# A change to a kernel

A Trainium2 kernel in raw Bass. Each change is traced through the code before it is run; then its result is given, and at the end why.

## The inputs

The reference program's inputs, by name, type and shape:

~~~text
dense_ctx: float32 [512, 16]
ids: int32 [512, 39]
tbl_0: float32 [1000, 16]
tbl_1: float32 [1250, 16]
tbl_2: float32 [1250, 16]
tbl_3: float32 [1250, 16]
tbl_4: float32 [12500, 16]
tbl_5: float32 [12500, 16]
tbl_6: float32 [125000, 16]
tbl_7: float32 [1000, 16]
tbl_8: float32 [1000, 16]
tbl_9: float32 [12500, 16]
tbl_10: float32 [125000, 16]
tbl_11: float32 [1000, 16]
tbl_12: float32 [1250, 16]
tbl_13: float32 [12500, 16]
tbl_14: float32 [1000, 16]
tbl_15: float32 [12500, 16]
tbl_16: float32 [1000, 16]
tbl_17: float32 [12500, 16]
tbl_18: float32 [12500, 16]
tbl_19: float32 [1000, 16]
tbl_20: float32 [125000, 16]
tbl_21: float32 [1000, 16]
tbl_22: float32 [12500, 16]
tbl_23: float32 [125000, 16]
tbl_24: float32 [1000, 16]
tbl_25: float32 [125000, 16]
tbl_26: float32 [12500, 16]
tbl_27: float32 [125000, 16]
tbl_28: float32 [125000, 16]
tbl_29: float32 [1250, 16]
tbl_30: float32 [125000, 16]
tbl_31: float32 [1000, 16]
tbl_32: float32 [1000, 16]
tbl_33: float32 [1000, 16]
tbl_34: float32 [12500, 16]
tbl_35: float32 [12500, 16]
tbl_36: float32 [125000, 16]
tbl_37: float32 [125000, 16]
tbl_38: float32 [12500, 16]
W_top1: float32 [400, 512]
b_top1: float32 [512]
W_top2: float32 [512, 256]
b_top2: float32 [256]
W_top3: float32 [256, 1]
L0_rec_f0: float32 [1521, 128]
L0_rec_f1: float32 [4992, 128]
L0_rec_f2: float32 [4992, 128]
~~~

## The kernel

This version passes the check below.

~~~python
from contextlib import ExitStack
import concourse.bass as bass
import numpy as np
from concourse import mybir
F32 = mybir.dt.float32
F32R = mybir.dt.float32r
I32 = mybir.dt.int32
ALU = mybir.AluOpType
ACT = mybir.ActivationFunctionType
AX_X = mybir.AxisListType.X
P = 128
BATCH = 512
FIELDS = 39
D = 16
MAPS = 128
CB = 32
CHUNKS = BATCH // CB
N = CB * D
SHIFTS = (FIELDS + 1) // 2
PER_TILE = 3
T0 = -(-SHIFTS // PER_TILE)
ROWS = PER_TILE * FIELDS
SB = 8
SUBS = CB // SB
FG = FIELDS + 1
H1, H2 = 512, 256
QUARTERS = BATCH // P
PER_QUARTER = CHUNKS // QUARTERS
AT_ONCE = P // CB
GATHERS = -(-FIELDS // AT_ONCE)
E_SLOTS = 3
AHEAD = 2 * GATHERS + 6
GATHERS_IN_SUB = [3, 3, 3, 1]
AGAIN = -(-(SHIFTS - 1) // AT_ONCE)
FIELDS_IN_ROW = FIELDS + AT_ONCE * AGAIN
WRITES = 3
PER_STRIP = 4
STRIPS = -(-FIELDS // PER_STRIP)
SLOTS = SUBS * STRIPS
Y_BANKS = 7
BY_ACT = ((0, 3, 5, 8),) * SUBS
BY_DVE = tuple(tuple(g for g in range(STRIPS) if g not in of_sub) for of_sub in BY_ACT)
PRODUCTS = 3
def strip_fields(g):
    return range(PER_STRIP * g, min(PER_STRIP * g + PER_STRIP, FIELDS))
def over_subs(count, u):
    return u // SUBS * sum(count(s) for s in range(SUBS)) + sum(count(s) for s in range(u % SUBS))
W1_PIECE = 8
W1_PIECES = -(-FIELDS // W1_PIECE)
Z_SLOTS = 3
DENSE_AT = 9
KEEP_DENSE_AT = 10
PRODUCT0_AT = [6, 9, 12, 15, 18, 21, 24]
LAYER0_AT = [12, 15, 18, 21, 24, 27, 30]
PRODUCT0_LATE_AT = [16, 18, 20, 22, 24, 26, 28]
LAYER0_LATE_AT = [22, 24, 26, 28, 30, 32, 34]
X1_HIGH_AT = 35
X1_LOW_AT = 36
SUM_X1_AT = 38
TURN_X0_AT = 6
KEEP_X0_T_AT = 8
DIAGONAL_AT = 20
LAYER2_AT = range(13, 21)
LAYER2_STEP = 5
KEEP_OUT1_AT = 12
KEEP_OUT2_AT = 21
TILES = 4
TILE_ROWS = P // TILES
TILE_B = SB // TILES
TILE_COLUMNS = TILE_B * FG
SUMS_AT = 9
LAST_SUMS_AT = 38
SUMS_OF = [(c, 0, SUBS) for c in range(CHUNKS - 1)] + [(CHUNKS - 1, 0, SUBS - 1), (CHUNKS - 1, SUBS - 1, SUBS)]
def sums_before(q):
    c, n = q // SLOTS, q % SLOTS
    return (c - 1 if c else 0) + (c > 0 and n >= SUMS_AT) + (c == CHUNKS - 1 and n >= LAST_SUMS_AT)
def slot_of_strip(q):
    return q + TILES * sums_before(q)
def slot_of_sums(e):
    if e == CHUNKS:
        return SLOTS * CHUNKS + TILES * e
    c, at = (e + 1, SUMS_AT) if e < CHUNKS - 1 else (CHUNKS - 1, LAST_SUMS_AT)
    return SLOTS * c + at + TILES * e
STRIP_IN = {slot_of_strip(q): q for q in range(SLOTS * CHUNKS)}
SUMS_IN = {slot_of_sums(e) + t: (e, t) for e in range(CHUNKS + 1) for t in range(TILES)}
def closes_quarter(c):
    return c > 0 and c % PER_QUARTER == 0
def w1_fields(i):
    return slice(W1_PIECE * i, min(W1_PIECE * i + W1_PIECE, FIELDS))
def build_program(nc, a):
    with ExitStack() as ctx:
        def sb(name, shape, dt=F32):
            return ctx.enter_context(nc.sbuf_tensor(name, shape, dt))
        def bank(name, shape, dt=F32):
            return ctx.enter_context(nc.psum_tensor(name, shape, dt))
        def sem(name):
            return ctx.enter_context(nc.semaphore(name))
        ident = sb("ident", [P, P])
        mask = sb("mask", [P, TILE_B])
        w0 = sb("w0", [ROWS, T0, MAPS])
        w1_hi = sb("w1_hi", [P, FIELDS, MAPS], F32R)
        w1_lo = sb("w1_lo", [P, FIELDS, MAPS], F32R)
        w2 = sb("w2", [P, FIELDS, MAPS])
        ids = sb("ids_sb", [P, CHUNKS + 1, GATHERS], I32)
        rows = sb("rows", [P, CHUNKS, GATHERS], I32)
        found = sb("found", [P, E_SLOTS, GATHERS, D])
        x0_thrice = sb("x0_thrice", [ROWS, 2, N])
        x0_once = sb("x0_once", [P, 2, N])
        shifted = sb("shifted", [P, T0, N])
        z0 = sb("z0", [ROWS, Z_SLOTS, N])
        x1_hi = sb("x1_hi", [MAPS, 2, N], F32R)
        x1_lo = sb("x1_lo", [MAPS, 2, N], F32R)
        x0_t = sb("x0_t", [P, 2, SUBS, FIELDS])
        x0_diag = sb("x0_diag", [P, SUBS, TILE_B, FG])
        first = sb("first", [P, 2, PER_STRIP, MAPS])
        scaled = sb("scaled", [P, 2, PER_STRIP, MAPS])
        added = sb("added", [P, 2, PER_STRIP, MAPS])
        product = sb("product", [P, PRODUCTS, PER_STRIP, MAPS])
        x2_t = sb("x2_t", [P, SUBS, MAPS])
        g_sum = sb("g_sum", [MAPS, FG, P])
        out0 = sb("out0", [MAPS, BATCH])
        out1 = sb("out1", [MAPS, BATCH])
        out2 = sb("out2", [MAPS, BATCH])
        dense = sb("dense_sb", [P, QUARTERS, D])
        dense_t = sb("dense_t", [P, BATCH])
        bias1 = sb("bias1", [P, H1 // P])
        bias2 = sb("bias2", [P, H2 // P])
        wt1 = sb("wt1", [P, 3, H1])
        wt1_dense = sb("wt1_dense", [P, H1])
        wt2 = sb("wt2", [P, H1 // P, H2])
        wt3 = sb("wt3", [P, H2 // P])
        w1_raw = g_sum[:, 0:FIELDS, :]
        w0_mirror = added[0:ROWS, :, :, :].rearrange("p u j m -> p (u j) m")[:, 0:T0, :]
        h1 = shifted[:, 0:H1 // P, :]
        h2 = product[:, 0:H2 // P, :, :].rearrange("p k j m -> p k (j m)")
        y = first[0:1, 0, :, :].rearrange("p j m -> p (j m)")
        strip = bank("strip", [P, Y_BANKS, PER_STRIP, MAPS])
        acc0 = bank("acc0", [MAPS, N])
        strip_flat = strip[:, :, :, :].rearrange("p y j m -> p y (j m)")
        x0_t_bank = [of.rearrange("p (s f) -> p s f", s=SUBS)
                     for of in (strip_flat[:, Y_BANKS - 1, :], acc0[:])]
        dense_bank = acc0[0:D, :]
        last_banks = [strip_flat[:, (slot_of_sums(CHUNKS) + t) % Y_BANKS, :] for t in range(TILES)]
        h1_bank = [acc0[:]] + [strip_flat[:, (slot_of_sums(CHUNKS) - 3 + m) % Y_BANKS, :] for m in range(3)]
        acc2 = [acc0[:, 0:P]] * (QUARTERS - 1) + [last_banks[0][:, 0:P]]
        h2_bank = [last_banks[1], last_banks[2]]
        y_bank = last_banks[3][0:1, :]
        ids_in = sem("ids_in")
        ident_in = sem("ident_in")
        mask_in = sem("mask_in")
        w0_in = sem("w0_in")
        w1_in = [sem(f"w1_in_{i}") for i in range(W1_PIECES)]
        w2_in = sem("w2_in")
        dense_in = sem("dense_in")
        dense_zeroed = sem("dense_zeroed")
        wt1_in = sem("wt1_in")
        wt2_in = sem("wt2_in")
        small_in = sem("small_in")
        rows_ready = sem("rows_ready")
        gathered = [sem(f"gathered_{e}") for e in range(E_SLOTS)]
        written = sem("written")
        thrice_in = [sem(f"thrice_in_{k}") for k in range(2)]
        once_in = [sem(f"once_in_{k}") for k in range(2)]
        shifted_in = [sem(f"shifted_in_{t}") for t in range(T0)]
        w0_ready = sem("w0_ready")
        w1_hi_ready = sem("w1_hi_ready")
        w1_lo_ready = sem("w1_lo_ready")
        mask_set = sem("mask_set")
        once_zeroed = sem("once_zeroed")
        dense_turned = sem("dense_turned")
        dense_kept = sem("dense_kept")
        z0_ready = sem("z0_ready")
        l0_step = sem("l0_step")
        x1_hi_ready = sem("x1_hi_ready")
        x1_lo_ready = sem("x1_lo_ready")
        out0_ready = sem("out0_ready")
        x0_t_turned = sem("x0_t_turned")
        x0_t_ready = sem("x0_t_ready")
        strip_ready = sem("strip_ready")
        scale_step = sem("scale_step")
        product_step = sem("product_step")
        add_step = sem("add_step")
        sum_step = sem("sum_step")
        x2_t_ready = sem("x2_t_ready")
        diag_ready = sem("diag_ready")
        g_ready = sem("g_ready")
        g_kept = sem("g_kept")
        out1_ready = sem("out1_ready")
        out2_done = sem("out2_done")
        out2_ready = sem("out2_ready")
        h1_done = sem("h1_done")
        h1_ready = sem("h1_ready")
        h2_done = sem("h2_done")
        h2_ready = sem("h2_ready")
        y_done = sem("y_done")
        y_ready = sem("y_ready")
        y_out = sem("y_out")
        def at_least(eng, s, value):
            if value > 0:
                eng.wait_ge(s, value)
        def scaled_before(u, g):
            return (over_subs(lambda s: sum(len(strip_fields(k)) for k in BY_DVE[s]), u)
                    + sum(len(strip_fields(k)) for k in BY_DVE[u % SUBS] if k < g))
        def products_before(u, g):
            return over_subs(lambda s: len(BY_ACT[s]), u) + sum(k < g for k in BY_ACT[u % SUBS])
        def adds_of(u):
            return len(BY_ACT[u % SUBS]) - 2
        def added_before(u):
            return over_subs(lambda s: adds_of(s) + 1, u)
        def product_slot(u, k):
            return over_subs(adds_of, u) + k
        def addition_of(m):
            u = max(u for u in range(SUBS * CHUNKS) if product_slot(u, 0) <= m and adds_of(u))
            return added_before(u) + m - product_slot(u, 0) + 1
        GATHERED = 16 * GATHERS
        WRITTEN = 16 * WRITES
        fields = nc.dram_tensor("x0_fields", (CHUNKS, FIELDS_IN_ROW, CB, D), F32, kind="Internal")
        def shifted_fields(c, shift, times, step):
            return bass.AP(fields, (c * FIELDS_IN_ROW + shift) * N, [[N, FIELDS], [step * N, times], [1, N]])
        def kept_of_quarter(quarter):
            return TILES * (PER_QUARTER * (quarter + 1) + (quarter == QUARTERS - 1))
        block = ctx.enter_context(nc.Block())
        @block.sync
        def _(sp):
            def write(c):
                e = c % E_SLOTS
                sp.wait_ge(gathered[e], GATHERED * (c // E_SLOTS + 1))
                for parts, begin, end, row in ((P, 0, GATHERS - 1, 0), (P - CB, GATHERS - 1, GATHERS, 0),
                                               (P, 0, AGAIN, FIELDS)):
                    row += AT_ONCE * begin
                    sp.dma_start(bass.AP(fields, (c * FIELDS_IN_ROW + row) * N,
                                         [[D, parts], [AT_ONCE * N, end - begin], [1, D]]),
                                 found[0:parts, e, begin:end, :]).then_inc(written, 16)
            def once(c):
                if c < 2:
                    sp.wait_ge(once_zeroed, 1)
                at_least(sp, x0_t_turned, c - 1)
                sp.dma_start(x0_once[0:FIELDS, c % 2, :], shifted_fields(c, 0, 1, 0)).then_inc(once_in[c % 2], 16)
            def read(c):
                sp.wait_ge(written, WRITTEN * (c + 1))
                at_least(sp, z0_ready, T0 * (c - 1))
                sp.dma_start(x0_thrice[:, c % 2, :], shifted_fields(c, 0, PER_TILE, 0)).then_inc(thrice_in[c % 2], 16)
                if c:
                    once(c)
                for t in range(T0):
                    at_least(sp, z0_ready, T0 * (c - 1) + t + 1 if c else 0)
                    sp.dma_start(shifted[0:ROWS, t, :],
                                 shifted_fields(c, PER_TILE * t, PER_TILE, 1)).then_inc(shifted_in[t], 16)
                    if c == 0 and t == 1:
                        once(c)
            sp.dma_start(ids[:], a["ids"]).then_inc(ids_in, 16)
            sp.dma_start(ident[:], a["ident"]).then_inc(ident_in, 16)
            sp.dma_start(mask[:], a["mask"]).then_inc(mask_in, 16)
            write(0)
            read(0)
            write(1)
            read(1)
            sp.dma_start(dense[:], a["dense_ctx"].rearrange("(t p) d -> p t d", p=P)).then_inc(dense_in, 16)
            sp.dma_start(w2[:], a["L0_rec_f2"]).then_inc(w2_in, 16)
            sp.dma_start(wt1[:], a["W_top1"][0:3 * MAPS, :].rearrange("(k p) n -> p k n", p=P)).then_inc(wt1_in, 16)
            sp.wait_ge(dense_zeroed, 2)
            sp.dma_start(wt1_dense[0:D, :], a["W_top1"][3 * MAPS:3 * MAPS + D, :]).then_inc(wt1_in, 16)
            sp.dma_start(wt2[:], a["W_top2"].rearrange("(k p) n -> p k n", p=P)).then_inc(wt2_in, 16)
            with nc.allow_non_contiguous_dma(reason="a few hundred words"):
                sp.dma_start(bias1[:], a["b_top1"].rearrange("(k p) -> p k", p=P)).then_inc(small_in, 16)
                sp.dma_start(bias2[:], a["b_top2"].rearrange("(k p) -> p k", p=P)).then_inc(small_in, 16)
                sp.dma_start(wt3[:], a["W_top3"].rearrange("(k p) o -> p (k o)", p=P)).then_inc(small_in, 16)
            for c in range(2, CHUNKS):
                write(c)
                read(c)
            sp.wait_ge(y_ready, 1)
            sp.dma_start(a["out"].rearrange("b o -> o b"), y).then_inc(y_out, 16)
            sp.wait_ge(y_out, 16)
        @block.gpsimd
        def _(pool):
            def gather(n):
                c, k = n // GATHERS, n % GATHERS
                if k == 0 and c >= E_SLOTS:
                    pool.wait_ge(written, WRITTEN * (c - E_SLOTS + 1))
                pool.indirect_dma_start(
                    out=found[:, c % E_SLOTS, k, :], out_offset=None, in_=a["tables"][:, :],
                    in_offset=bass.IndirectOffsetOnAxis(ap=rows[:, c, k:k + 1], axis=0),
                ).then_inc(gathered[c % E_SLOTS], 16)
            def add_product(u, k):
                pool.wait_ge(product_step, products_before(u, 0) + k + 3)
                if k:
                    pool.wait_ge(add_step, added_before(u) + k)
                pool.tensor_tensor(added[:, u % 2, :, :], added[:, u % 2, :, :],
                                   product[:, product_slot(u, k) % PRODUCTS, :, :], ALU.add).then_inc(add_step, 1)
            def add_scaled(u):
                pool.wait_ge(add_step, added_before(u) + adds_of(u))
                pool.wait_ge(scale_step, scaled_before(u + 1, 0))
                pool.tensor_tensor(added[:, u % 2, :, :], added[:, u % 2, :, :], scaled[:, u % 2, :, :],
                                   ALU.add).then_inc(add_step, 1)
                pool.wait_ge(add_step, added_before(u + 1))
                pool.tensor_tensor(added[:, u % 2, 0:2, :], added[:, u % 2, 0:2, :], added[:, u % 2, 2:4, :],
                                   ALU.add).then_inc(sum_step, 1)
                pool.wait_ge(sum_step, u + 1)
                at_least(pool, g_ready, u // SUBS)
                pool.tensor_tensor(x2_t[:, u % SUBS, :], added[:, u % 2, 0, :], added[:, u % 2, 1, :],
                                   ALU.add).then_inc(x2_t_ready, 1)
            def add_first_rows(begin, end):
                pool.tensor_tensor(rows[:, begin:end, :], ids[:, begin:end, :],
                                   ids[:, CHUNKS:CHUNKS + 1, :].to_broadcast([P, end - begin, GATHERS]),
                                   ALU.add).then_inc(rows_ready, 1)
            pool.wait_ge(ids_in, 16)
            add_first_rows(0, 1)
            pool.wait_ge(rows_ready, 1)
            gather(0)
            add_first_rows(1, CHUNKS)
            pool.wait_ge(rows_ready, 2)
            for n in range(1, AHEAD):
                gather(n)
            next_one = AHEAD
            for c in range(CHUNKS):
                for s in range(SUBS):
                    u = c * SUBS + s
                    left = min(GATHERS_IN_SUB[s], CHUNKS * GATHERS - next_one)
                    for k in range(adds_of(u)):
                        add_product(u, k)
                        if left:
                            gather(next_one)
                            next_one, left = next_one + 1, left - 1
                    add_scaled(u)
                    for _ in range(left):
                        gather(next_one)
                        next_one += 1
            assert next_one == CHUNKS * GATHERS
        @block.vector
        def _(dve):
            def products0(c, t):
                if t == 0:
                    dve.wait_ge(thrice_in[c % 2], 16 * (c // 2 + 1))
                dve.wait_ge(shifted_in[t], 16 * (c + 1))
                at_least(dve, l0_step, T0 * c + t - Z_SLOTS + 1)
                dve.tensor_tensor(z0[:, (T0 * c + t) % Z_SLOTS, :], shifted[0:ROWS, t, :],
                                  x0_thrice[:, c % 2, :], ALU.mult).then_inc(z0_ready, 1)
            def low_x1(c):
                at_least(dve, strip_ready, SLOTS * (c - 1))
                dve.wait_ge(x1_hi_ready, c + 1)
                dve.tensor_tensor(x1_lo[:, c % 2, :], acc0[:], x1_hi[:, c % 2, :].bitcast(F32),
                                  ALU.subtract).then_inc(x1_lo_ready, 1)
            def sum_x1(c):
                dve.tensor_reduce(out0[:, c * CB:c * CB + CB], acc0[:].rearrange("m (b d) -> m b d", d=D),
                                  AX_X, ALU.add).then_inc(out0_ready, 1)
            def diagonal(c):
                dve.wait_ge(x0_t_ready, c + 1)
                at_least(dve, g_ready, c)
                dve.tensor_tensor(
                    x0_diag[:, :, :, 0:FIELDS],
                    x0_t[:, c % 2, :, :].rearrange("p s (o f) -> p s o f", o=1).to_broadcast([P, SUBS, TILE_B, FIELDS]),
                    mask[:].rearrange("p (a b o) -> p a b o", a=1, o=1).to_broadcast([P, SUBS, TILE_B, FIELDS]),
                    ALU.mult).then_inc(diag_ready, 1)
            def scale(c, s, g):
                u = SUBS * c + s
                q = SLOTS * c + STRIPS * s + g
                if g == BY_DVE[s][0]:
                    if s == 0:
                        dve.wait_ge(x0_t_ready, c + 1)
                    at_least(dve, x2_t_ready, u - 1)
                    dve.wait_ge(product_step, products_before(u, 0) + 1)
                dve.wait_ge(strip_ready, q + 1)
                for j, f in enumerate(strip_fields(g)):
                    into = scaled[:, u % 2, j, :]
                    if g == BY_DVE[s][0]:
                        onto = first[:, u % 2, j, :]
                    else:
                        onto = into
                        dve.wait_ge(scale_step, scaled_before(u, g) + j - PER_STRIP + 1)
                    dve.scalar_tensor_tensor(into, strip[:, slot_of_strip(q) % Y_BANKS, j, :], x0_t[:, c % 2, s, f:f + 1], onto,
                                             ALU.mult, ALU.add).then_inc(scale_step, 1)
            dve.memset(x0_once[:], 0.0).then_inc(once_zeroed, 1)
            dve.memset(dense_t[:], 0.0).then_inc(dense_zeroed, 1)
            dve.memset(wt1_dense[:], 0.0).then_inc(dense_zeroed, 1)
            dve.wait_ge(mask_in, 16)
            dve.tensor_copy(x0_diag[:, :, :, FIELDS], mask[:].rearrange("p (o b) -> p o b", o=1)
                            .to_broadcast([P, SUBS, TILE_B])).then_inc(mask_set, 1)
            dve.wait_ge(w0_in, 32)
            dve.tensor_tensor(w0[:], w0[:], w0_mirror, ALU.add).then_inc(w0_ready, 1)
            def low_w1(i):
                of = w1_fields(i)
                dve.wait_ge(w1_hi_ready, i + 1)
                dve.tensor_tensor(w1_lo[:, of, :], w1_raw[:, of, :], w1_hi[:, of, :].bitcast(F32),
                                  ALU.subtract).then_inc(w1_lo_ready, 1)
            for i in range(W1_PIECES - 1):
                low_w1(i)
            for t in range(T0):
                products0(0, t)
            low_w1(W1_PIECES - 1)
            low_x1(0)
            sum_x1(0)
            for c in range(CHUNKS):
                for n in range(SLOTS):
                    s, g = n // STRIPS, n % STRIPS
                    if c + 1 < CHUNKS:
                        at = PRODUCT0_LATE_AT if closes_quarter(c) else PRODUCT0_AT
                        if n in at:
                            products0(c + 1, at.index(n))
                        if n == X1_LOW_AT:
                            low_x1(c + 1)
                        if n == SUM_X1_AT:
                            sum_x1(c + 1)
                    if n == DIAGONAL_AT:
                        diagonal(c)
                    if g in BY_DVE[s]:
                        scale(c, s, g)
        @block.scalar
        def _(act):
            def high_x1(c):
                at_least(act, strip_ready, SLOTS * (c - 1))
                act.wait_ge(l0_step, T0 * c + T0)
                act.copy(x1_hi[:, c % 2, :], acc0[:]).then_inc(x1_hi_ready, 1)
            def keep_x0_t(c):
                at_least(act, scale_step, scaled_before(SUBS * (c - 1), 0) if c else 0)
                at_least(act, diag_ready, c - 1)
                act.wait_ge(x0_t_turned, c + 1)
                act.copy(x0_t[:, c % 2, :, :], x0_t_bank[c > 0][:, :, 0:FIELDS]).then_inc(x0_t_ready, 1)
            def keep_g(e):
                c, begin, end = SUMS_OF[e]
                act.wait_ge(g_ready, e + 1)
                if begin == 0 and closes_quarter(c):
                    act.wait_ge(out1_ready, c // PER_QUARTER)
                    act.wait_ge(out2_done, c // PER_QUARTER)
                at = c % PER_QUARTER * CB
                kept = g_sum[:, :, at + SB * begin:at + SB * end].rearrange("g f (s t b) -> g t f s b", t=TILES, b=TILE_B)
                for t in range(TILES):
                    found_sums = strip_flat[:, (slot_of_sums(e) + t) % Y_BANKS, 0:TILE_COLUMNS * (end - begin)]
                    act.copy(kept[:, t, :, :, :], found_sums.rearrange("g (s b f) -> g f s b", b=TILE_B, f=FG)
                             ).then_inc(g_kept, 1)
            def keep_out1(quarter):
                act.wait_ge(g_kept, kept_of_quarter(quarter))
                act.copy(out1[:, P * quarter:P * quarter + P], g_sum[:, FIELDS, :]).then_inc(out1_ready, 1)
            def keep_out2(quarter):
                act.wait_ge(out2_done, quarter + 1)
                act.copy(out2[:, P * quarter:P * quarter + P], acc2[quarter]).then_inc(out2_ready, 1)
            def scale(c, s, g):
                u = SUBS * c + s
                q = SLOTS * c + STRIPS * s + g
                k = BY_ACT[s].index(g)
                if k == 0:
                    if s == 0:
                        act.wait_ge(x0_t_ready, c + 1)
                    at_least(act, scale_step, scaled_before(u - 2, 0) + PER_STRIP if u >= 2 else 0)
                    into = first[:, u % 2, :, :]
                elif k == 1:
                    at_least(act, x2_t_ready, u - 1)
                    into = added[:, u % 2, :, :]
                else:
                    m = product_slot(u, k - 2)
                    if m >= PRODUCTS:
                        act.wait_ge(add_step, addition_of(m - PRODUCTS))
                    into = product[:, m % PRODUCTS, :, :]
                act.wait_ge(strip_ready, q + 1)
                for j, f in enumerate(strip_fields(g)):
                    last = act.activation(into[:, j, :], strip[:, slot_of_strip(q) % Y_BANKS, j, :], ACT.Copy,
                                          scale=x0_t[:, c % 2, s, f:f + 1])
                last.then_inc(product_step, 1)
            act.dma_start(w0[:], a["w0_upper"]).then_inc(w0_in, 16)
            act.dma_start(w0_mirror, a["w0_lower"]).then_inc(w0_in, 16)
            for i in range(W1_PIECES):
                act.dma_start(w1_raw[:, w1_fields(i), :], a["L0_rec_f1"][:, w1_fields(i), :]).then_inc(w1_in[i], 16)
            for i in range(W1_PIECES):
                act.wait_ge(w1_in[i], 16)
                act.copy(w1_hi[:, w1_fields(i), :], w1_raw[:, w1_fields(i), :]).then_inc(w1_hi_ready, 1)
            keep_x0_t(0)
            high_x1(0)
            act.wait_ge(w1_lo_ready, W1_PIECES)
            for c in range(CHUNKS):
                for n in range(SLOTS):
                    s, g = n // STRIPS, n % STRIPS
                    if c == 2 and n == KEEP_DENSE_AT:
                        act.wait_ge(dense_turned, 1)
                        act.wait_ge(dense_zeroed, 2)
                        act.copy(dense_t[0:D, :], dense_bank).then_inc(dense_kept, 1)
                    if c + 1 < CHUNKS:
                        if n == X1_HIGH_AT:
                            high_x1(c + 1)
                        if n == KEEP_X0_T_AT:
                            keep_x0_t(c + 1)
                    if c and n == SUMS_AT:
                        keep_g(c - 1)
                    if c == CHUNKS - 1 and n == LAST_SUMS_AT:
                        keep_g(c)
                    if closes_quarter(c) and n == KEEP_OUT1_AT:
                        keep_out1(c // PER_QUARTER - 1)
                    if closes_quarter(c) and n == KEEP_OUT2_AT:
                        keep_out2(c // PER_QUARTER - 1)
                    if g in BY_ACT[s]:
                        scale(c, s, g)
            keep_g(CHUNKS)
            keep_out1(QUARTERS - 1)
            keep_out2(QUARTERS - 1)
            act.wait_ge(small_in, 48)
            for m in range(H1 // P):
                act.wait_ge(h1_done, m + 1)
                act.activation(h1[:, m, :], h1_bank[m], ACT.Relu, bias=bias1[:, m:m + 1]).then_inc(h1_ready, 1)
            for m in range(H2 // P):
                act.wait_ge(h2_done, m + 1)
                act.activation(h2[:, m, :], h2_bank[m], ACT.Relu, bias=bias2[:, m:m + 1]).then_inc(h2_ready, 1)
            act.wait_ge(y_done, 1)
            act.copy(y, y_bank).then_inc(y_ready, 1)
        @block.tensor
        def _(pe):
            def layer0(c, t):
                pe.wait_ge(z0_ready, T0 * c + t + 1)
                if t == 0:
                    if c:
                        pe.wait_ge(x0_t_ready, c + 1)
                    if c == 3:
                        pe.wait_ge(dense_kept, 1)
                    at_least(pe, out0_ready, c)
                    if closes_quarter(c - 1):
                        pe.wait_ge(out2_ready, (c - 1) // PER_QUARTER)
                pe.matmul(acc0[:], w0[:, t, :], z0[:, (T0 * c + t) % Z_SLOTS, :],
                          start=(t == 0), stop=(t == T0 - 1)).then_inc(l0_step, 1)
            def turn_x0(c):
                pe.wait_ge(once_in[c % 2], 16 * (c // 2 + 1))
                at_least(pe, out0_ready, c)
                for s in range(SUBS):
                    last = pe.transpose(x0_t_bank[c > 0][:, s, :], x0_once[:, c % 2, P * s:P * s + P], ident[:])
                last.then_inc(x0_t_turned, 1)
            def drained(slot):
                if slot in SUMS_IN:
                    e, t = SUMS_IN[slot]
                    pe.wait_ge(g_kept, TILES * e + t + 1)
                    return
                u, k = STRIP_IN[slot] // STRIPS, STRIP_IN[slot] % STRIPS
                if k in BY_ACT[u % SUBS]:
                    pe.wait_ge(product_step, products_before(u, k) + 1)
                else:
                    pe.wait_ge(scale_step, scaled_before(u, k + 1))
            def layer1(c, s, g):
                slot = slot_of_strip(SLOTS * c + STRIPS * s + g)
                if slot >= Y_BANKS:
                    drained(slot - Y_BANKS)
                first_strip = s == 0 and g == 0
                if first_strip:
                    pe.wait_ge(x1_hi_ready, c + 1)
                columns = slice(P * s, P * s + P)
                of_strip = strip_fields(g)
                of = slice(of_strip[0], of_strip[-1] + 1)
                if c == 0 and s == 0:
                    pe.wait_ge(w1_lo_ready, of_strip[-1] // W1_PIECE + 1)
                into = strip[:, slot % Y_BANKS, 0:len(of_strip), :].rearrange("p j m -> p (j m)")
                hi = w1_hi[:, of, :].rearrange("p f m -> p (f m)")
                lo = w1_lo[:, of, :].rearrange("p f m -> p (f m)")
                pe.matmul(into, x1_hi[:, c % 2, columns], hi, start=True, stop=False)
                pe.matmul(into, x1_hi[:, c % 2, columns], lo, start=False, stop=False)
                if first_strip:
                    pe.wait_ge(x1_lo_ready, c + 1)
                pe.matmul(into, x1_lo[:, c % 2, columns], hi, start=False, stop=True).then_inc(strip_ready, 1)
            def sum_products(e):
                c, begin, end = SUMS_OF[e]
                slot = slot_of_sums(e)
                pe.wait_ge(x2_t_ready, SUBS * c + end)
                pe.wait_ge(diag_ready, c + 1)
                for t in range(TILES):
                    drained(slot + t - Y_BANKS)
                for s in range(begin, end):
                    into = slice(TILE_COLUMNS * (s - begin), TILE_COLUMNS * (s - begin + 1))
                    for t in range(TILES):
                        of = slice(TILE_ROWS * t, TILE_ROWS * t + TILE_ROWS)
                        last = pe.matmul(strip_flat[:, (slot + t) % Y_BANKS, into], x2_t[of, s, :],
                                         x0_diag[of, s, :, :].rearrange("p b f -> p (b f)"), start=True, stop=True,
                                         tile_position=(TILE_ROWS * t, 0))
                last.then_inc(g_ready, 1)
            def layer2(quarter, of_fields):
                if of_fields[0] == 0:
                    pe.wait_ge(w2_in, 16)
                    pe.wait_ge(g_kept, kept_of_quarter(quarter))
                    if quarter < QUARTERS - 1:
                        pe.wait_ge(out0_ready, PER_QUARTER * (quarter + 1) + 1)
                        pe.wait_ge(x0_t_ready, PER_QUARTER * (quarter + 1) + 2)
                for f in of_fields:
                    last = pe.matmul(acc2[quarter], w2[:, f, :], g_sum[:, f, :],
                                     start=(f == 0), stop=(f == FIELDS - 1))
                if of_fields[-1] == FIELDS - 1:
                    last.then_inc(out2_done, 1)
            pe.wait_ge(ident_in, 16)
            turn_x0(0)
            pe.wait_ge(w0_ready, 1)
            for t in range(T0):
                layer0(0, t)
            pe.wait_ge(mask_set, 1)
            pe.wait_ge(x0_t_ready, 1)
            for c in range(CHUNKS):
                for n in range(SLOTS):
                    s, g = n // STRIPS, n % STRIPS
                    if c == 2 and n == DENSE_AT:
                        pe.wait_ge(dense_in, 16)
                        pe.wait_ge(x0_t_ready, c + 2)
                        for t in range(QUARTERS):
                            last = pe.transpose(dense_bank[:, P * t:P * t + P], dense[:, t, :], ident[:])
                        last.then_inc(dense_turned, 1)
                    if c + 1 < CHUNKS:
                        at = LAYER0_LATE_AT if closes_quarter(c) else LAYER0_AT
                        if n in at:
                            layer0(c + 1, at.index(n))
                        if n == TURN_X0_AT:
                            turn_x0(c + 1)
                    if c and n == SUMS_AT:
                        sum_products(c - 1)
                    if c == CHUNKS - 1 and n == LAST_SUMS_AT:
                        sum_products(c)
                    if closes_quarter(c) and n in LAYER2_AT:
                        at = LAYER2_STEP * LAYER2_AT.index(n)
                        layer2(c // PER_QUARTER - 1, range(at, min(at + LAYER2_STEP, FIELDS)))
                    layer1(c, s, g)
            last_sums = slot_of_sums(CHUNKS)
            pe.wait_ge(wt1_in, 32)
            pe.wait_ge(out0_ready, CHUNKS)
            for m in range(H1 // P):
                if m:
                    drained(last_sums - 4 + m)
                pe.matmul(h1_bank[m], wt1[:, 0, P * m:P * m + P], out0[:], start=True, stop=False)
            def top1_dense(m):
                pe.matmul(h1_bank[m], wt1_dense[:, P * m:P * m + P], dense_t[:], start=False, stop=False)
            sum_products(CHUNKS)
            pe.wait_ge(dense_kept, 1)
            top1_dense(0)
            layer2(QUARTERS - 1, range(FIELDS))
            for m in range(1, H1 // P):
                top1_dense(m)
            pe.wait_ge(out1_ready, QUARTERS)
            for m in range(H1 // P):
                pe.matmul(h1_bank[m], wt1[:, 1, P * m:P * m + P], out1[:], start=False, stop=False)
            pe.wait_ge(out2_ready, QUARTERS)
            for m in range(H1 // P):
                pe.matmul(h1_bank[m], wt1[:, 2, P * m:P * m + P], out2[:], start=False, stop=True).then_inc(h1_done, 1)
            pe.wait_ge(wt2_in, 16)
            for k in range(H1 // P):
                pe.wait_ge(h1_ready, k + 1)
                for m in range(H2 // P):
                    mm = pe.matmul(h2_bank[m], wt2[:, k, P * m:P * m + P], h1[:, k, :],
                                   start=(k == 0), stop=(k == H1 // P - 1))
                    if k == H1 // P - 1:
                        mm.then_inc(h2_done, 1)
            pe.wait_ge(small_in, 48)
            for k in range(H2 // P):
                pe.wait_ge(h2_ready, k + 1)
                last = pe.matmul(y_bank, wt3[:, k:k + 1], h2[:, k, :], start=(k == 0), stop=(k == H2 // P - 1))
            last.then_inc(y_done, 1)
def shift_rows():
    upper = np.full((ROWS, T0), -1)
    lower = np.full((ROWS, T0), -1)
    for s in range(SHIFTS):
        for g in range(FIELDS):
            row, t, h = PER_TILE * g + s % PER_TILE, s // PER_TILE, (g + s) % FIELDS
            upper[row, t] = g * FIELDS + h
            if s:
                lower[row, t] = h * FIELDS + g
    return upper, lower
def by_gathers(of_fields):
    laid = of_fields[:, [*range(FIELDS), 0]].astype(np.int32)
    return laid.reshape(len(of_fields), GATHERS, AT_ONCE).transpose(0, 2, 1)
def kernel(**inputs):
    import concourse.bacc as bacc
    from concourse.bass_utils import run_bass_kernel_spmd
    arrays = {name: np.ascontiguousarray(value) for name, value in inputs.items()}
    arrays["ident"] = np.eye(P, dtype=np.float32)
    arrays["mask"] = np.tile(np.repeat(np.eye(TILE_B, dtype=np.float32), D, axis=0), (TILES, 1))
    tables = [arrays.pop(f"tbl_{f}") for f in range(FIELDS)]
    starts = np.cumsum([0] + [len(table) for table in tables[:-1]])
    arrays["tables"] = np.concatenate(tables)
    of_chunks = by_gathers(arrays["ids"]).reshape(CHUNKS, CB, AT_ONCE, GATHERS).transpose(2, 1, 0, 3)
    first_rows = np.repeat(by_gathers(starts[None])[0], CB, axis=0)
    arrays["ids"] = np.concatenate((of_chunks.reshape(P, CHUNKS, GATHERS), first_rows[:, None]), axis=1)
    w0_rows = arrays.pop("L0_rec_f0")
    for name, rows in zip(("w0_upper", "w0_lower"), shift_rows()):
        laid = np.zeros((*rows.shape, MAPS), w0_rows.dtype)
        laid[rows >= 0] = w0_rows[rows[rows >= 0]]
        arrays[name] = laid
    for name in ("L0_rec_f1", "L0_rec_f2"):
        arrays[name] = np.ascontiguousarray(arrays[name].reshape(FIELDS, MAPS, MAPS).transpose(1, 0, 2))
    nc = bacc.Bacc("TRN2", target_bir_lowering=False, num_devices=1)
    a = {name: nc.dram_tensor(f"in_{name}", value.shape, mybir.dt.from_np(value.dtype), kind="ExternalInput").ap()
         for name, value in arrays.items()}
    a["out"] = nc.dram_tensor("out_y", (BATCH, 1), F32, kind="ExternalOutput").ap()
    build_program(nc, a)
    result = run_bass_kernel_spmd(nc, [{f"in_{name}": value for name, value in arrays.items()}], core_ids=[0])
    return result.results[0]["out_y"]
~~~

## The check

Each version is built for the chip and then run in the instruction-level simulator with its race detector on. The run must end, and the outputs must be finite and agree with the reference within bounds. A version can fail by a data race, a semaphore race, a deadlock, NaN or inf, wrong values, a read of memory that it has not written, or a refusal by the build. The simulator fills memory that was never written with NaN and refuses most reads of bytes that still belong to an earlier tile. The race detector takes semaphore waits and drains, with what follows from them, as order. Queue order serves between TensorE's matmuls and transposes, except in the row-tile case below; on another engine it does not order a compute instruction's write after an earlier compute instruction's read, whatever the distance. It also counts as data races, when nothing orders them, two engines on one PSUM bank and 32-partition quadrant, reads included; two matmuls from different row tiles of one tiling mode into one bank and quadrant; and two Pool instructions in which different Q7 cores both read or both write the same 16 partitions, the cores being counted from each operand's start partition. A wait on an engine's compute instruction covers its earlier compute instructions. Most reads of SBUF or PSUM bytes last written under another tensor's name are refused, padding included.

## Change 1, to the kernel above

~~~diff
--- before.py
+++ after.py
@@ -48,8 +48,6 @@
 W1_PIECE = 8
 W1_PIECES = -(-FIELDS // W1_PIECE)
 Z_SLOTS = 3
-DENSE_AT = 9
-KEEP_DENSE_AT = 10
 PRODUCT0_AT = [6, 9, 12, 15, 18, 21, 24]
 LAYER0_AT = [12, 15, 18, 21, 24, 27, 30]
 PRODUCT0_LATE_AT = [16, 18, 20, 22, 24, 26, 28]
@@ -127,6 +125,7 @@
         bias2 = sb("bias2", [P, H2 // P])
         wt1 = sb("wt1", [P, 3, H1])
         wt1_dense = sb("wt1_dense", [P, H1])
+        h1_dense = sb("h1_dense", [P, H1 // P, BATCH])
         wt2 = sb("wt2", [P, H1 // P, H2])
         wt3 = sb("wt3", [P, H2 // P])
         w1_raw = g_sum[:, 0:FIELDS, :]
@@ -153,6 +152,8 @@
         w2_in = sem("w2_in")
         dense_in = sem("dense_in")
         dense_zeroed = sem("dense_zeroed")
+        wt1_dense_in = sem("wt1_dense_in")
+        bias1_in = sem("bias1_in")
         wt1_in = sem("wt1_in")
         wt2_in = sem("wt2_in")
         small_in = sem("small_in")
@@ -188,7 +189,10 @@
         out1_ready = sem("out1_ready")
         out2_done = sem("out2_done")
         out2_ready = sem("out2_ready")
+        h1_dense_done = sem("h1_dense_done")
+        h1_dense_kept = sem("h1_dense_kept")
         h1_done = sem("h1_done")
+        h1_added = sem("h1_added")
         h1_ready = sem("h1_ready")
         h2_done = sem("h2_done")
         h2_ready = sem("h2_ready")
@@ -251,18 +255,18 @@
             sp.dma_start(ids[:], a["ids"]).then_inc(ids_in, 16)
             sp.dma_start(ident[:], a["ident"]).then_inc(ident_in, 16)
             sp.dma_start(mask[:], a["mask"]).then_inc(mask_in, 16)
+            sp.dma_start(dense[:], a["dense_ctx"].rearrange("(t p) d -> p t d", p=P)).then_inc(dense_in, 16)
+            sp.wait_ge(dense_zeroed, 2)
+            sp.dma_start(wt1_dense[0:D, :], a["W_top1"][3 * MAPS:3 * MAPS + D, :]).then_inc(wt1_dense_in, 16)
+            with nc.allow_non_contiguous_dma(reason="a few hundred words"):
+                sp.dma_start(bias1[:], a["b_top1"].rearrange("(k p) -> p k", p=P)).then_inc(bias1_in, 16)
             write(0)
             read(0)
             write(1)
             read(1)
-            sp.dma_start(dense[:], a["dense_ctx"].rearrange("(t p) d -> p t d", p=P)).then_inc(dense_in, 16)
-            sp.dma_start(w2[:], a["L0_rec_f2"]).then_inc(w2_in, 16)
             sp.dma_start(wt1[:], a["W_top1"][0:3 * MAPS, :].rearrange("(k p) n -> p k n", p=P)).then_inc(wt1_in, 16)
-            sp.wait_ge(dense_zeroed, 2)
-            sp.dma_start(wt1_dense[0:D, :], a["W_top1"][3 * MAPS:3 * MAPS + D, :]).then_inc(wt1_in, 16)
             sp.dma_start(wt2[:], a["W_top2"].rearrange("(k p) n -> p k n", p=P)).then_inc(wt2_in, 16)
             with nc.allow_non_contiguous_dma(reason="a few hundred words"):
-                sp.dma_start(bias1[:], a["b_top1"].rearrange("(k p) -> p k", p=P)).then_inc(small_in, 16)
                 sp.dma_start(bias2[:], a["b_top2"].rearrange("(k p) -> p k", p=P)).then_inc(small_in, 16)
                 sp.dma_start(wt3[:], a["W_top3"].rearrange("(k p) o -> p (k o)", p=P)).then_inc(small_in, 16)
             for c in range(2, CHUNKS):
@@ -404,6 +408,9 @@
                         diagonal(c)
                     if g in BY_DVE[s]:
                         scale(c, s, g)
+            for m in range(H1 // P):
+                dve.wait_ge(h1_done, m + 1)
+                dve.tensor_tensor(h1[:, m, :], h1_bank[m], h1_dense[:, m, :], ALU.add).then_inc(h1_added, 1)
         @block.scalar
         def _(act):
             def high_x1(c):
@@ -459,19 +466,23 @@
             act.dma_start(w0_mirror, a["w0_lower"]).then_inc(w0_in, 16)
             for i in range(W1_PIECES):
                 act.dma_start(w1_raw[:, w1_fields(i), :], a["L0_rec_f1"][:, w1_fields(i), :]).then_inc(w1_in[i], 16)
+            act.wait_ge(dense_turned, 1)
+            act.wait_ge(dense_zeroed, 2)
+            act.copy(dense_t[0:D, :], dense_bank).then_inc(dense_kept, 1)
             for i in range(W1_PIECES):
                 act.wait_ge(w1_in[i], 16)
                 act.copy(w1_hi[:, w1_fields(i), :], w1_raw[:, w1_fields(i), :]).then_inc(w1_hi_ready, 1)
+            act.wait_ge(bias1_in, 16)
+            for m in range(H1 // P):
+                act.wait_ge(h1_dense_done, m + 1)
+                act.activation(h1_dense[:, m, :], strip_flat[:, m, :], ACT.Identity, bias=bias1[:, m:m + 1]
+                               ).then_inc(h1_dense_kept, 1)
             keep_x0_t(0)
             high_x1(0)
             act.wait_ge(w1_lo_ready, W1_PIECES)
             for c in range(CHUNKS):
                 for n in range(SLOTS):
                     s, g = n // STRIPS, n % STRIPS
-                    if c == 2 and n == KEEP_DENSE_AT:
-                        act.wait_ge(dense_turned, 1)
-                        act.wait_ge(dense_zeroed, 2)
-                        act.copy(dense_t[0:D, :], dense_bank).then_inc(dense_kept, 1)
                     if c + 1 < CHUNKS:
                         if n == X1_HIGH_AT:
                             high_x1(c + 1)
@@ -490,10 +501,10 @@
             keep_g(CHUNKS)
             keep_out1(QUARTERS - 1)
             keep_out2(QUARTERS - 1)
-            act.wait_ge(small_in, 48)
             for m in range(H1 // P):
-                act.wait_ge(h1_done, m + 1)
-                act.activation(h1[:, m, :], h1_bank[m], ACT.Relu, bias=bias1[:, m:m + 1]).then_inc(h1_ready, 1)
+                act.wait_ge(h1_added, m + 1)
+                act.activation(h1[:, m, :], h1[:, m, :], ACT.Relu).then_inc(h1_ready, 1)
+            act.wait_ge(small_in, 32)
             for m in range(H2 // P):
                 act.wait_ge(h2_done, m + 1)
                 act.activation(h2[:, m, :], h2_bank[m], ACT.Relu, bias=bias2[:, m:m + 1]).then_inc(h2_ready, 1)
@@ -506,8 +517,6 @@
                 if t == 0:
                     if c:
                         pe.wait_ge(x0_t_ready, c + 1)
-                    if c == 3:
-                        pe.wait_ge(dense_kept, 1)
                     at_least(pe, out0_ready, c)
                     if closes_quarter(c - 1):
                         pe.wait_ge(out2_ready, (c - 1) // PER_QUARTER)
@@ -577,21 +586,25 @@
                 if of_fields[-1] == FIELDS - 1:
                     last.then_inc(out2_done, 1)
             pe.wait_ge(ident_in, 16)
+            pe.wait_ge(dense_in, 16)
+            for t in range(QUARTERS):
+                last = pe.transpose(dense_bank[:, P * t:P * t + P], dense[:, t, :], ident[:])
+            last.then_inc(dense_turned, 1)
+            pe.wait_ge(wt1_dense_in, 16)
+            pe.wait_ge(dense_kept, 1)
+            for m in range(H1 // P):
+                pe.matmul(strip_flat[:, m, :], wt1_dense[:, P * m:P * m + P], dense_t[:], start=True, stop=True
+                          ).then_inc(h1_dense_done, 1)
             turn_x0(0)
             pe.wait_ge(w0_ready, 1)
             for t in range(T0):
                 layer0(0, t)
             pe.wait_ge(mask_set, 1)
+            pe.wait_ge(h1_dense_kept, H1 // P)
             pe.wait_ge(x0_t_ready, 1)
             for c in range(CHUNKS):
                 for n in range(SLOTS):
                     s, g = n // STRIPS, n % STRIPS
-                    if c == 2 and n == DENSE_AT:
-                        pe.wait_ge(dense_in, 16)
-                        pe.wait_ge(x0_t_ready, c + 2)
-                        for t in range(QUARTERS):
-                            last = pe.transpose(dense_bank[:, P * t:P * t + P], dense[:, t, :], ident[:])
-                        last.then_inc(dense_turned, 1)
                     if c + 1 < CHUNKS:
                         at = LAYER0_LATE_AT if closes_quarter(c) else LAYER0_AT
                         if n in at:
@@ -607,23 +620,24 @@
                         layer2(c // PER_QUARTER - 1, range(at, min(at + LAYER2_STEP, FIELDS)))
                     layer1(c, s, g)
             last_sums = slot_of_sums(CHUNKS)
-            pe.wait_ge(wt1_in, 32)
+            pe.wait_ge(wt1_in, 16)
             pe.wait_ge(out0_ready, CHUNKS)
             for m in range(H1 // P):
                 if m:
                     drained(last_sums - 4 + m)
                 pe.matmul(h1_bank[m], wt1[:, 0, P * m:P * m + P], out0[:], start=True, stop=False)
-            def top1_dense(m):
-                pe.matmul(h1_bank[m], wt1_dense[:, P * m:P * m + P], dense_t[:], start=False, stop=False)
+            def top1_out1(m, columns):
+                pe.matmul(h1_bank[m][:, columns], wt1[:, 1, P * m:P * m + P], out1[:, columns], start=False, stop=False)
+            early = slice(0, BATCH - P)
+            pe.wait_ge(out1_ready, QUARTERS - 1)
+            for m in range(3):
+                top1_out1(m, early)
             sum_products(CHUNKS)
-            pe.wait_ge(dense_kept, 1)
-            top1_dense(0)
+            top1_out1(3, early)
             layer2(QUARTERS - 1, range(FIELDS))
-            for m in range(1, H1 // P):
-                top1_dense(m)
             pe.wait_ge(out1_ready, QUARTERS)
             for m in range(H1 // P):
-                pe.matmul(h1_bank[m], wt1[:, 1, P * m:P * m + P], out1[:], start=False, stop=False)
+                top1_out1(m, slice(BATCH - P, BATCH))
             pe.wait_ge(out2_ready, QUARTERS)
             for m in range(H1 // P):
                 pe.matmul(h1_bank[m], wt1[:, 2, P * m:P * m + P], out2[:], start=False, stop=True).then_inc(h1_done, 1)
@@ -635,7 +649,7 @@
                                    start=(k == 0), stop=(k == H1 // P - 1))
                     if k == H1 // P - 1:
                         mm.then_inc(h2_done, 1)
-            pe.wait_ge(small_in, 48)
+            pe.wait_ge(small_in, 32)
             for k in range(H2 // P):
                 pe.wait_ge(h2_ready, k + 1)
                 last = pe.matmul(y_bank, wt3[:, k:k + 1], h2[:, k, :], start=(k == 0), stop=(k == H2 // P - 1))
~~~

### Trace

1. The diff, in order.
   - Constants: `DENSE_AT` and `KEEP_DENSE_AT` go.
   - SBUF: `h1_dense` [128, 4, 512] fp32 is added.
   - Semaphores: `wt1_dense_in`, `bias1_in`, `h1_dense_done`, `h1_dense_kept` and `h1_added` are added.
   - Sync: loads of `dense`, `wt1_dense` and `bias1` move ahead of `write(0)`. The lines for `dense`, `w2`, the `dense_zeroed` wait, `wt1_dense` and `bias1` leave the later place.
   - Vector: a tail of four adds from `h1_bank[m]` into `h1`.
   - Scalar: the `dense_bank` copy moves to the start, four Identity activations fill `h1_dense` from strip banks 0 to 3, and the tail runs Relu in place on `h1`. `small_in` is now 32.
   - Tensor: dense transposes and four matmuls come first, there is a wait on `h1_dense_kept`, the c == 2 and c == 3 pieces go, and the out1 product is split by columns.

2. Space. `h1_dense` adds 4·512·4 = 8192 bytes per partition. The large tensors are w1_hi, w1_lo and w2 at 19968 each, g_sum at 20480 and shifted at 14336. With all the rest the old total is 168368, so the new one is 176560 bytes. About 208 KiB (212992) is usable, so it fits.

3. Does the early sync wait block the start? `sp.wait_ge(dense_zeroed, 2)` needs two Vector memsets. Vector begins with three memsets and no wait before them, so the value reaches 2. The `wt1_dense[0:D]` load then follows the zeroing of all 128 rows. The scalar queue's w0 and w1 loads do not depend on sync.

4. The dense transposes. PE waits `ident_in` 16 and `dense_in` 16, both of them issued by sync before its `dense_zeroed` wait. Four transposes of [128, 16] write acc0[0:16, 0:512], and the last increments `dense_turned`. Scalar waits `dense_turned` 1 and `dense_zeroed` 2, then copies into `dense_t[0:D]`. Could `layer0(0, 0)` write acc0 under that copy? `pe.wait_ge(dense_kept, 1)` stands between, on the PE queue. The same wait covers `dense_t` for the matmuls, and its zeroed rows come through scalar's own wait on `dense_zeroed`.

5. The four new matmuls write banks 0 to 3 with `start=True`, 512 fp32 columns each, one bank apiece. Scalar reads bank m after `h1_dense_done` m+1. PE at that time may be in bank 1 to 3, or bank 6 in `turn_x0(0)`, or acc0: all different banks from the one being read. The first layer1 strip, slot 0, writes bank 0. It comes after `pe.wait_ge(h1_dense_kept, H1 // P)`, so all four reads are finished. Slot 6 reuses the `x0_t_bank[0]` bank after `x0_t_ready` 1, which is still waited for.

6. The operands: Identity on PSUM fp32 with a [128, 1] SBUF bias is an ordinary activation form. `bias1` is written before use by `bias1_in` 16.

7. Is there a start-up cycle? Scalar: dense copy, w1_hi pieces, h1_dense, `keep_x0_t(0)`, `high_x1(0)`. PE: dense, h1_dense matmuls, `turn_x0(0)`, seven layer0 steps. Vector: w0 add, `low_w1` 0 to 3, `products0`. PE's h1_dense matmuls need only `wt1_dense_in` and `dense_kept`. Vector's `low_w1` needs only scalar's w1_hi copies, which stand before scalar's wait on `h1_dense_done`. `l0_step` 7 then lets `high_x1(0)` run. No cycle closes here.

8. Removed waits. The c == 2 block carried `dense_in` and `x0_t_ready` 4, and the c == 3 one carried `dense_kept`. They guarded acc0 around the dense transposes, which are no longer there. For the remaining acc0 users at c = 2, `turn_x0(3)` at n = 6 has `out0_ready` 3. `layer0(3, 0)` at n = 12 has `x0_t_ready` 4 and `out0_ready` 3, so acc0 stays guarded.

9. What increments each semaphore touched on sync? `wt1_in`: one load, 16, and PE waits 16. `small_in`: bias2 and wt3, 32, and both waits are 32. `wt2_in`: 16. `w2_in`: the hunk has `-            sp.dma_start(w2[:], a["L0_rec_f2"]).then_inc(w2_in, 16)` and no `+` line holds it. The added sync lines name dense, wt1_dense and bias1 only. The scalar queue's loads are w0, w0_mirror and w1_raw. Pool issues gathers only. No line in the new version writes `w2` or increments `w2_in`.

10. Who waits for it? `layer2` keeps `pe.wait_ge(w2_in, 16)` when `of_fields[0] == 0`. The first call is at c = 4 (`closes_quarter(4)`), n = 13 (the first of `LAYER2_AT`), with at = 0. PE stops there with `w2_in` at 0 and 16 wanted.

11. What follows: PE issues no layer1 strip from q = 173 on, so `strip_ready` stays at 173. Scalar's next work needs later strips, and `keep_out2(0)` at n = 21 needs `out2_done` 1. Vector's `scale` waits on `strip_ready` too. Pool waits for products, sync for `z0_ready`. `y_ready` is never reached. The wait shields the matmuls, so the unwritten w2 is never read.

12. Remaining tail, for completeness. Vector's add waits `h1_done` m+1, reads one PSUM operand and one SBUF operand, and scalar's Relu waits `h1_added` m+1. The early out1 columns 0 to 383 are covered by `out1_ready` 3, and columns 384 to 511 by 4. `top1_out1(3, early)` comes after `sum_products(CHUNKS)`, as the dense step for m = 3 did before. None of this is reached.

13. Weighing. Up to c = 4, n = 13, the new accesses to acc0 and banks 0 to 3 are closed by `dense_kept` and `h1_dense_kept`. Nothing found precedes the missing load, and that failure holds on every schedule: PE waits for a semaphore that no instruction raises. The forecast is a hang at the first `layer2`.

Verdict before the run: it deadlocks (chance of passing: 2 in 100).

### Result

The version deadlocked.

~~~text
DeadlockException: Deadlock detected!
simulate(): machine quiescent with 10 timeline(s) still parked — deadlock:
  Core 0: PE is stuck at I-8183 (EventSemaphore, just before kernel.py:584): w2_in (Sem109) is 0 and must be >= 16. Nothing found on this core adds to it.
  Core 0: PL is stuck at I-861 (TensorTensor, kernel.py:292): product_step (Sem149) is 69 and must be >= 71. ACT I-5956 (Activation, kernel.py:462) would add 1, but comes 3 instructions after I-5953, where ACT is stuck; 186 more instructions would add to it.
  Core 0: DVE is stuck at I-2778 (EventSemaphore, just before kernel.py:374): strip_ready (Sem147) is 173 and must be >= 175. PE I-8193 (Matmult, kernel.py:560) would add 1, but comes 9 instructions after I-8183, where PE is stuck; 466 more instructions would add to it.
  Core 0: SP is stuck at I-193 (DMACopy, kernel.py:235): gathered_0 (Sem118) is 464 and must be >= 480. PL I-864 (DMACopy, kernel.py:284) would add 16, but comes 2 instructions after I-861, where PL is stuck; 30 more instructions would add to it.
  Core 0: ACT is stuck at I-5953 (Activation, kernel.py:462): strip_ready (Sem147) is 173 and must be >= 174. PE I-8193 (Mat
~~~

## Trying a fix

Steps 9 and 10 found it: PE stops at I-8183 with w2_in at 0 of 16, and nothing adds to it. Parked waits on strip_ready at 173 follow from that. The repair restores the lost w2 load on sync, at its old place after read(1).

~~~diff
--- before.py
+++ after.py
@@ -265,4 +265,5 @@
             write(1)
             read(1)
+            sp.dma_start(w2[:], a["L0_rec_f2"]).then_inc(w2_in, 16)
             sp.dma_start(wt1[:], a["W_top1"][0:3 * MAPS, :].rearrange("(k p) n -> p k n", p=P)).then_inc(wt1_in, 16)
             sp.dma_start(wt2[:], a["W_top2"].rearrange("(k p) n -> p k n", p=P)).then_inc(wt2_in, 16)
~~~

One load raises w2_in to exactly 16 and fills w2 before layer2 reads it; no space is added. The remaining risk is the tail the hang hid. There, h1_done covers the bank and old shifted reads, h1_added covers Relu, the PE queue carries h1_dense_kept forward, and out1_ready covers each column slice. The h1 and h2 banks stay distinct, so a pass is expected. Chance of passing: 93 in 100.

The patched version passed the check.

The run confirms the cause: with the one load restored the check passes, the moved dense work and the tail included; the patched version was not run on a chip. The patch cures the fault, since it supplies both the data of `w2` and the count of `w2_in`. It gives up no part of the change and adds no wait. The load could also stand beside the scalar queue's weight loads.

## Why change 1 failed

A `wait_ge` for a count above 0 whose semaphore no instruction raises never ends; the rule comes from the code. Before the change, the sync queue's load of `w2` carried the increment, so the wait in `layer2` ended once the data had landed. A chip would hang as well: the Trainium skill's page on debugging hangs names unsatisfiable semaphore waits as a usual cause. No chip run is shown.

The trace in hindsight. The forecast was right, and by the true cause. Steps 9 and 10 decided it.

Step 11 is false in "sync for `z0_ready`": sync is parked on `gathered_0`, in `write(6)`: at 464 of 480 it lacks one gather, which stands behind Pool's stalled `add_product`.

Step 8 is false in part in "They guarded acc0": the `dense_in` wait guarded the loaded `dense`; `x0_t_ready` and `dense_kept` guarded acc0.

The patched version differs from the failing one only by the restored load, so the simulator accepts the moved dense work and the new tail as well; this settles nothing about the chip.

To carry over. When a change moves a group of loads along a queue, match every removed `dma_start` with an added one, unless its data and its increment are no longer needed. For each wait that stays, find the lines whose increments reach its count.
